# A change to a kernel

A Trainium2 kernel in raw Bass. Each change is traced through the code before it is run; then its result is given, and at the end why.

## The inputs

The reference program's inputs, by name, type and shape:

~~~text
x: float32 [2, 1024, 512]
ctx_1024: float32 [2, 2048, 512]
g_xattn: float32 [1]
g_ffn: float32 [1]
L0_xattn_cos: float32 [2048, 32]
L0_xattn_sin: float32 [2048, 32]
L0_xattn_ln_lat_g: float32 [512]
L0_xattn_ln_lat_b: float32 [512]
L0_xattn_ln_ctx_g: float32 [512]
L0_xattn_ln_ctx_b: float32 [512]
L0_xattn_Wq: float32 [512, 1024]
L0_xattn_Wkv: float32 [512, 2048]
L0_xattn_Wo: float32 [1024, 512]
L0_xattn_bo: float32 [512]
L0_ffn_rhs: float32 [512, 512]
~~~

## The kernel

This version passes the check below. Parts that the changes do not touch are left out, as marked.

~~~python
from contextlib import ExitStack
import concourse.bass as bass
from concourse import mybir
F32 = mybir.dt.float32
F32R = mybir.dt.float32r
BF16 = mybir.dt.bfloat16
ALU = mybir.AluOpType
ACT = mybir.ActivationFunctionType
AX = mybir.AxisListType
P = 128
BATCH = 2
NQ = 1024
NS = 2048
DIM = 512
HEADS = 16
DHEAD = 64
HALF = DHEAD // 2
INNER = HEADS * DHEAD
KT = DIM // P
CH = 512
CT = CH // P
QCH = BATCH * NQ // CH
CCH = BATCH * NS // CH
QUADS = HEADS // 4
PAIRS = HEADS // 2
ALLPAIRS = BATCH * PAIRS
STEPS = NS // P
OT = INNER // P
SUM_ROWS = P // 4
EPS = 1e-5
# ... lines 31 to 33 left out
INT8_MAX = 127.0
ROUND = 12582912.0
def flamingo_kernel(
# ... lines 37 to 43 left out
    sin_t: bass.AP,
    affines: bass.AP,
    wq: bass.AP,
    wkv: bass.AP,
# ... lines 48 to 53 stand in the diff
    k_scr = nc.dram_tensor("k_scr", (BATCH, QUADS, 4, P, NS), F32, kind="Internal").ap()
    v_scr = nc.dram_tensor("v_scr", (BATCH * NS, INNER), F32, kind="Internal").ap()
# ... lines 56 to 61 stand in the diff
        ident = sb("ident", [P, P])
        ident_bf = sb("ident_bf", [P, P], BF16)
        ones = sb("ones", [P, P])
        eps_col = sb("eps_col", [P, 1])
        gates = sb("gates", [P, 2])
        gate_tanh = sb("gate_tanh", [P, 2])
        with ExitStack() as early:
            esb, _, _ = tools(nc, early)
            w_stage = esb("w_stage", [P, 2, 2048])
            raw = esb("raw", [P, 2, CT, DIM])
            tok = esb("tok", [P, KT, CH])
        k_st = [sb("k_st0", [P, 2, NS], F32R)]
        q_st = [sb("q_st0", [P, 2, NQ], F32R)]
        v_st = [sb("v_st0", [P, STEPS, P])]
        o_raw = sb("o_raw", [P, NQ])
# ... lines 77 to 82 stand in the diff
                    for half in range(2):
                        row = a * DHEAD + half * HALF
                        sp.dma_start(k_st[slot][row:row + HALF, part, :].bitcast(F32),
                                     k_scr[b, quad, 2 * part + half, bass.ds((j + a) * HALF, HALF), :]
                                     ).then_inc(kqv_in[slot], 16)
            sp.dma_start(q_st[slot][:, :, :].bitcast(F32),
                         q_scr[b, bass.ds(pair * P, P), :, :]).then_inc(kqv_in[slot], 16)
            sp.dma_start(v_st[slot][:, :, :],
# ... lines 91 to 112 stand in the diff
        self.o_hi = sb("o_hi", [P, 2, OT, P], F32R)
        self.wo_hi = sb("wo_hi", [P, OT, DIM], F32R)
        self.wo_lo = sb("wo_lo", [P, OT, DIM], F32R)
        self.rhs_qt = sb("rhs_qt", [P, KT, DIM], BF16)
        self.scale_row = sb("scale_row", [P, DIM])
        self.bo_gated = sb("bo_gated", [P, DIM])
        self.o_raw = o_raw
        self.o_out = o_out
        self.recip = sb("recip", [P, NQ])
        self.sum_row = sb("sum_row", [P, CH])
        self.sum_sq = sb("sum_sq", [P, 2, 4, CH // P])
        self.sum_both = sb("sum_both", [P, 2, 2, CH // P])
# ... lines 125 to 130 stand in the diff
        self.sum_joined = sem("sum_joined")
        self.rec_made = sem("rec_made")
        self.rec_stored = [sem(f"rec_stored{i}") for i in range(2)]
        self.rec_in = [sem(f"rec_in{i}") for i in range(2)]
        self.o_copied = sem("o_copied")
        self.o_made = sem("o_made")
        self.o_stored = [sem(f"o_stored{i}") for i in range(2)]
class PairEnds:
    def __init__(self, late, sum_scr, rec_scr, o_scr):
        self.late, self.sum_scr, self.rec_scr, self.o_scr = late, sum_scr, rec_scr, o_scr
    def store_sums(self, sp, n, half):
        late = self.late
        sp.wait_ge(late.sum_copied, 2 * n + half + 1)
        sp.dma_start(self.sum_scr[n, half], late.sum_row[0:P:SUM_ROWS, :]).then_inc(late.sum_stored, 16)
    def load_sums(self, sp, n, half):
        late = self.late
# ... lines 147 to 150 left out
        late = self.late
# ... lines 152 to 155 left out
        late = self.late
# ... lines 157 to 161 left out
        late = self.late
# ... lines 163 to 167 left out
        late = self.late
# ... lines 169 to 177 left out
        late = self.late
# ... lines 179 to 185 left out
def tools(nc, ctx):
    def sb(name, shape, dt=F32):
        return ctx.enter_context(nc.sbuf_tensor(name, shape, dt))
    def ps(name, shape, dt=F32):
        return ctx.enter_context(nc.psum_tensor(name, shape, dt))
    def sem(name):
        return ctx.enter_context(nc.semaphore(name))
    return sb, ps, sem
def split_product(pe, acc, stationary, moving, waits=((), (), ())):
    terms = [(s, m) for a, b in ((0, 0), (1, 0), (0, 1))
             for s, m in zip(stationary[a], moving[b], strict=True)]
    for n, (s, m) in enumerate(terms):
        if n % KT == 0:
            for sem, value in waits[n // KT]:
# ... lines 200 to 208 stand in the diff
    moments = sb("moments", [P, CT, 6])
    spacer = sb("spacer", [P, 1])
# ... lines 211 to 220 left out
    with ExitStack() as latents_only:
        lsb, _, _ = tools(nc, latents_only)
# ... lines 223 to 232 left out
    k_lo = sb("k_lo", [P, 2, 2, CH], F32R)
    wkv_lo = sb("wkv_lo", [P, KT, 2 * INNER], F32R)
# ... lines 235 to 240 stand in the diff
    consts_set = sem("consts_set")
    ident_set = sem("ident_set")
# ... lines 243 to 270 left out
    ctx_rstd_made = sem("ctx_rstd_made")
    stat_stored = sem("stat_stored")
# ... lines 273 to 278 stand in the diff
    tok_lo_made = sem("tok_lo_made")
    q_summed = sem("q_summed")
# ... lines 281 to 308 left out
    block = ctx.enter_context(nc.Block())
    @block.sync
    def _(sp):
# ... lines 312 to 344 left out
        def load_stage(w):
# ... lines 346 to 357 left out
            else:
                row = (w - 2) * P
                for k in range(2):
                    sp.dma_start(w_stage[:, s, k * INNER:(k + 1) * INNER],
                                 wkv[row:row + P, k * INNER:(k + 1) * INNER]).then_inc(stage_in[s], 16)
        def store_q(n, m):
            g = MT * n + m
            s = g % QSLOT
            b, c0 = n * CH // NQ, n * CH % NQ
            for part, made, t in ((0, q_hi_made, q_hi), (1, q_lo_made, q_lo)):
# ... lines 368 to 373 stand in the diff
            sp.dma_start(raw[:, 0, t, :], x[t * P:(t + 1) * P, :]).then_inc(front_in[t], 16)
        load_stage(0)
        sp.dma_start(gains[:, :, :], affines).then_inc(gains_in, 16)
# ... lines 377 to 380 left out
        for n in range(QCH):
            for m in range(MT):
                store_q(n, m)
                if m == 0 and n + 2 < QCH:
                    load_chunk(n + 2, n % 2, chunk_rows(n + 2))
                if m == 0 and n + 2 >= QCH:
# ... lines 387 to 394 stand in the diff
                    load_rope(m // 2 - 1, m // 2 - 1, (m // 2 - 1) * CH)
        def store_v(c, t, tok0):
            sp.wait_ge(v_copied, CT * c + t + 1)
            sp.dma_start(v_scr[bass.ds(tok0 + t * P, P), :], v_out[:, t, :]).then_inc(v_stored[t], 16)
        def store_k(c, quad, b, s0, part):
            s = quad % 2
            made, t = ((k_hi_made, k_hi), (k_lo_made, k_lo))[part]
            sp.wait_ge(made, QUADS * c + quad + 1)
            for half in range(2):
                sp.dma_start(k_scr[b, quad, 2 * part + half, :, bass.ds(s0, CH)],
# ... lines 405 to 410 stand in the diff
                    store_k(c, j, b, s0, 0)
                    if order[order.index(("k", j)) + 1][0] == "k":
# ... lines 413 to 415 left out
                before = order[order.index(("v", j)) - 1]
                if before[0] == "k":
# ... lines 418 to 423 stand in the diff
            if ahead:
                load_rope(c + 2, slot, sp.snap(((c + 2) % 4) * CH))
# ... lines 426 to 429 left out
        for s in range(QSLOT):
            sp.wait_ge(q_stored[s], 32 * QCH * MT // QSLOT)
        for s in range(CT):
            sp.wait_ge(v_stored[s], 16 * (CCH - 2))
        for s in range(2):
# ... lines 435 to 440 stand in the diff
            sp.wait_ge(q_stored[s], 32 * QCH * MT // QSLOT)
        for s in range(2):
            sp.wait_ge(k_stored[s], 64 * CCH * QUADS // 2)
    @block.gpsimd
    def _(pool):
        pool.memset(ident[:, :], 0.0).then_inc(consts_set, 1)
        pool.memset(ident_bf[:, :], 0.0).then_inc(consts_set, 1)
        pool.memset(ones[:, :], 1.0).then_inc(consts_set, 1)
        pool.memset(eps_col[:, :], EPS).then_inc(consts_set, 1)
        pool.memset(eps_sq[:, :], EPS * EPS).then_inc(consts_set, 1)
        pool.wait_ge(consts_set, 5)
        for m in (ident, ident_bf):
            pool.affine_select(out=m[:, :], in_=m[:, :], compare_op=ALU.not_equal, fill=1.0, base=0,
                               pattern=[[-1, P]], channel_multiplier=1).then_inc(ident_set, 1)
        def split_wkv(w):
            pool.wait_ge(w_hi_made, w + 1)
            k = w - 2
            pool.tensor_tensor(wkv_lo[:, k, :], w_stage[:, w % WST, :], wkv_hi[:, k, :].bitcast(F32),
                               ALU.subtract).then_inc(wkv_lo_made, 1)
        for w in range(2, 6):
            split_wkv(w)
    @block.scalar
    def _(act):
# ... lines 464 to 471 left out
        def sqrt(n, part=CHUNK):
            tiles, _, meanvar_made, std_made, _, _ = part
            twice = isinstance(n, int) and n < QCH
            act.wait_ge(meanvar_made, turns_before(n, part) + 1)
            act.activation(std[:, tiles], meanvar[:, tiles, 1], ACT.Sqrt, bias=(eps_sq if twice else eps_col)[:, 0:1],
                           scale=1.0 + EPS if twice else 1.0).then_inc(std_made, 1)
        def affine(n):
# ... lines 479 to 481 left out
            for k in range(KT):
                act.wait_ge(turned, KT * n + k + 1)
                act.activation(tok[:, k, :], turn_ps[:, k, :], ACT.Identity, bias=gains[:, which + 1, k:k + 1],
                               scale=gains[:, which, k:k + 1]).then_inc(affine_made, 1)
# ... lines 486 to 488 left out
        def affine_columns(c, slot):
            act.wait_ge(scaled, c + 1)
# ... lines 491 to 496 stand in the diff
        act.dma_start(gates[:, 0:1], g_xattn.broadcast_to((P, 1))).then_inc(gates_in, 16)
        act.dma_start(gates[:, 1:2], g_ffn.broadcast_to((P, 1))).then_inc(gates_in, 16)
        act.wait_ge(consts_set, 5)
        act.activation(warm[:, 0:1], eps_col[:, :], ACT.Sqrt)
        for part in SINGLE:
# ... lines 502 to 506 left out
        for n in range(QCH):
            for m in range(MT):
# ... lines 509 to 512 left out
                act.activation(q_hi[:, g % QSLOT, :], proj_ps[:, g % 4, :], ACT.Copy).then_inc(q_hi_made, 1)
# ... lines 514 to 517 left out
                if m == 6 and n + 2 == QCH:
                    sqrt_rows(0, 0)
                if m == (4 if n == 0 else 3) and n + 1 < QCH:
# ... lines 521 to 526 stand in the diff
            if ahead:
                sqrt_rows(c + 1, 1 - slot)
            for what, j in order:
                if what == "k":
                    if isinstance(c, int) and c == 0 and j == 0:
                        act.wait_ge(q_summed, QCH * MT)
                        for s in range(QSLOT):
                            act.wait_ge(q_stored[s], 32 * QCH * MT // QSLOT)
                    act.wait_ge(k_summed, QUADS * c + j + 1)
# ... lines 536 to 541 stand in the diff
                act.wait_ge(v_summed, CT * c + j + 1)
                if not (isinstance(c, int) and c == 0):
                    act.wait_ge(v_stored[j], 16 * c)
                act.activation(v_out[:, j, :], banks(what, j, order), ACT.Copy).then_inc(v_copied, 1)
# ... lines 546 to 554 left out
    def _(dve):
        def measure(n, slot, part=CHUNK):
            tiles, moments_made, meanvar_made, _, _, _ = part
# ... lines 558 to 569 left out
        def normalise(n, slot, part=CHUNK):
# ... lines 571 to 578 left out
        def measure_rows(c, slot):
            dve.wait_ge(raw_in[0], 16 * (c + QCH // 2))
# ... lines 581 to 590 left out
        def invert_rows(c, slot):
            dve.wait_ge(ctx_std_made, c + 1)
            dve.reciprocal(stat[:, slot, 1, :], std[:, :]).then_inc(ctx_rstd_made, 1)
        def normalise_columns(c, slot):
            spread = [rows[:, slot, f:f + 1, :].broadcast_to((P, KT, CH)) for f in range(2)]
            dve.wait_ge(ctok_in[slot], 16 * (c // 2 + 1))
            dve.wait_ge(rows_in[slot], 32 * (c // 2 + 1))
# ... lines 598 to 603 stand in the diff
                part = slice(half * KT // 2, (half + 1) * KT // 2)
                dve.wait_ge(affine_made, KT * n + part.stop)
                last = dve.tensor_copy(tok_hi[:, slot, part, :], source[:, part, :])
            last.then_inc(tok_hi_made, 1)
            dve.wait_ge(tok_hi_made, n + 1)
            dve.tensor_tensor(tok_lo[:, slot, :, :], source[:, :, :], tok_hi[:, slot, :, :].bitcast(F32),
                              ALU.subtract).then_inc(tok_lo_made, 1)
        def wq_rest(w):
            dve.wait_ge(w_hi_made, w + 1)
            dve.tensor_tensor(wq_lo[:, w, :, :], w_stage[:, w, :].rearrange("p (t c) -> p t c", c=WQ_COLS),
                              wq_hi[:, w, :, :].bitcast(F32), ALU.subtract).then_inc(w_lo_made, 1)
        for i, part in enumerate(SINGLE):
# ... lines 616 to 623 left out
        for n in range(QCH):
            slot = (n + 1) % 2
            for m in range(MT):
                g = MT * n + m
                dve.wait_ge(q_hi_made, g + 1)
                dve.tensor_tensor(q_lo[:, g % QSLOT, :], proj_ps[:, g % 4, :],
                                  q_hi[:, g % QSLOT, :].bitcast(F32), ALU.subtract).then_inc(q_lo_made, 1)
                if (n, m) == (0, 0):
                    normalise(1, 1)
                if m == 5 and n + 2 < QCH:
# ... lines 634 to 639 stand in the diff
                    invert_rows(0, 0)
                if m == 1 and n + 1 == QCH:
# ... lines 642 to 644 left out
        def context_chunk(c, slot, ahead):
# ... lines 646 to 648 left out
            for j in range(QUADS):
# ... lines 650 to 652 left out
                for f, made in ((0, k_cos), (1, k_sin)):
                    last = dve.tensor_tensor(made[:, :, :], k_raw[:, s, :, :],
# ... lines 655 to 659 left out
                dve.tensor_tensor(k_rot[:, s, 0, :], k_cos[:, 0, :], k_sin[:, 1, :], ALU.subtract).then_inc(k_rotated, 1)
                dve.tensor_tensor(k_rot[:, s, 1, :], k_cos[:, 1, :], k_sin[:, 0, :], ALU.add).then_inc(k_rotated, 1)
# ... lines 662 to 666 left out
                dve.tensor_tensor(k_lo[:, s, :, :], k_rot[:, s, :, :], k_hi[:, s, :, :].bitcast(F32),
# ... lines 668 to 673 stand in the diff
                    tok_split(c + QCH + 1, 1 - slot, ctok[1 - slot])
# ... lines 675 to 680 left out
    def _(pe):
        def turn(n, slot):
            pe.wait_ge(normed, n)
            for k in range(KT):
# ... lines 685 to 688 left out
                last.then_inc(turned, 1)
# ... lines 690 to 720 left out
        def context_chunk(c, slot, ahead, order=IN_TURN):
# ... lines 722 to 748 left out
        with pe.Fori(0, CCH // 2 - 1) as i:
# ... lines 750 to 757 stand in the diff
    BATCHES = UNITS // BATCH_UNITS
    HALF_BATCHES = BATCHES // 2
    BANKS = 3
    ADDS = 2 * HALF_BATCHES - 1
    k_st.append(sb("k_st1", [P, 2, NS], F32R))
    q_st.append(sb("q_st1", [P, 2, NQ], F32R))
# ... lines 764 to 778 stand in the diff
    added = sem("added")
# ... lines 780 to 799 stand in the diff
        body(0, 0)
        body(1, 1)
        with eng.Fori(1, ALLPAIRS // 2 - 1) as i:
# ... lines 803 to 806 left out
    block = ctx.enter_context(nc.Block())
    @block.sync
    def _(sp):
        def load(n, slot, b, pair):
            quad, j = sp.snap(pair // 2), sp.snap((pair % 2) * 2)
            if not first(n, 2):
                sp.wait_ge(valued, BATCHES * (n - 1))
            load_pair(sp, slot, b, quad, j, pair)
        def after(n, where, before, loading=None):
            ends.store_sums(sp, n, 0)
            ends.load_sums(sp, n, 0)
            if before is not None:
                ends.store_output(sp, n - 1, 1, *before)
            ends.store_reciprocals(sp, n, 0)
            ends.load_reciprocals(sp, n, 0)
            if loading is not None:
                load(n + 2, *loading)
            ends.store_sums(sp, n, 1)
            ends.load_sums(sp, n, 1)
# ... lines 826 to 844 stand in the diff
                here, last, ahead = [(sp.snap((n + d) // PAIRS), sp.snap((n + d) % PAIRS)) for d in (0, -1, 2)]
                after(n, here, last, (slot,) + ahead)
        n = ALLPAIRS - 2
        after(n, (BATCH - 1, PAIRS - 2), (BATCH - 1, PAIRS - 3))
        for half in range(2):
            sp.wait_ge(late.o_stored[half], 16 * PAIRS)
        for t in range(2):
            sp.dma_start(late.o_in[:, t, :, :],
                         o_scr[0, :, t * P:(t + 1) * P].rearrange("(k p) n -> p k n", p=P)).then_inc(late.o_loaded[t], 16)
# ... lines 854 to 857 left out
    def _(pe):
        def scores(n, slot, b):
            if b == 0:
                pe.wait_ge(kqv_in[slot], KQV * (n // 2 + 1))
            for u in range(b * BATCH_UNITS, (b + 1) * BATCH_UNITS):
# ... lines 863 to 868 left out
                for t, (k_part, q_part) in enumerate(TERMS):
                    for a in range(2):
                        rows = slice(a * DHEAD, (a + 1) * DHEAD)
# ... lines 872 to 874 left out
        def values(n, slot, b):
# ... lines 876 to 878 left out
            for i in range(BATCH_UNITS):
                s = (b * BATCH_UNITS + i) % STEPS
                for a in range(2):
                    rows = slice(a * DHEAD, (a + 1) * DHEAD)
                    last = pe.matmul(value_ps[rows, :], v_st[slot][:, s, rows], prob[:, b % 2, i, a * CH:(a + 1) * CH],
                                     start=(s == 0), stop=(s == STEPS - 1))
            last.then_inc(valued, 1)
        def sums(n, half):
# ... lines 887 to 917 stand in the diff
                if b >= 1:
                    values(n, slot, b - 1)
                elif not first(n):
                    values(n - 1, 1 - slot, BATCHES - 1)
                if b == 1 and not first(n):
# ... lines 923 to 932 stand in the diff
    @block.scalar
    def _(act):
# ... lines 935 to 942 left out
        def copy_values(n, half):
# ... lines 944 to 946 left out
            act.activation(late.o_raw[:, half * CH:(half + 1) * CH], value_ps[:, :], ACT.Copy).then_inc(late.o_copied, 1)
        def copy_sums(n, half):
            act.wait_ge(summed, 2 * n + half + 1)
# ... lines 950 to 958 stand in the diff
                    copy_values(n - 1, 1)
                if b == HALF_BATCHES + 1:
                    copy_values(n, 0)
                if b == 2 and not first(n):
# ... lines 963 to 982 stand in the diff
        copy_values(ALLPAIRS - 1, 1)
# ... lines 984 to 1013 stand in the diff
            dve.tensor_scalar(tile, tile, CLIP_LOW, CLIP_HIGH, ALU.max, ALU.min).then_inc(clipped, 1)
        def add_probs(n, b):
            half, part = divmod(b, HALF_BATCHES)
# ... lines 1017 to 1020 left out
            if part == 0:
                if not first(n):
                    dve.wait_ge(summed, 2 * (n - 1) + half + 1)
                dve.tensor_tensor(total, halves[0], halves[1], ALU.add).then_inc(added, 1)
                return
            for j in range(2):
                dve.wait_ge(added, before + j)
                dve.tensor_tensor(total, total, halves[j], ALU.add).then_inc(added, 1)
        def pair(n, slot):
            for b in range(BATCHES):
                clip(n, b)
                add_probs(n, b)
                if b == 7 and not (isinstance(n, int) and n == ALLPAIRS - 1):
                    ends.reciprocals(dve, n, 0)
                if b == 1 and not first(n):
                    ends.normalise(dve, n - 1, 0)
                if b == 3 and not first(n):
# ... lines 1038 to 1056 stand in the diff
    TPB = NQ // P
    DEPTH = 5
    PEELED = TPB
    LAST = ALLPAIRS - 1
# ... lines 1061 to 1103 left out
    def first(t, k=1):
        return isinstance(t, int) and t < k
# ... lines 1106 to 1119 left out
    block = ctx.enter_context(nc.Block())
    @block.sync
    def _(sp):
        def load_x(t, s, row):
            if not first(t, 2):
                sp.wait_ge(biased, t - 1)
            sp.dma_start(x_in[:, s, :], x[bass.ds(row, P), :]).then_inc(x_loaded[s], 16)
        def turn(t, slots):
            b, col, row = sp.snap(t // TPB), sp.snap((t % TPB) * P), sp.snap((t - 1) * P)
            s = slots[0]
            if there(t) and not first(t, 2):
                sp.wait_ge(o_lo_made, t - 1)
                sp.dma_start(late.o_in[:, s, :, :],
                             o_scr[b, :, bass.ds(col, P)].rearrange("(k p) n -> p k n", p=P)
                             ).then_inc(late.o_loaded[s], 16)
            if there(t - 1):
                load_x(t - 1, slots[1], row)
            if isinstance(t, int) and t == 1:
                ends.store_sums(sp, LAST, 1)
            if isinstance(t, int) and t == 2:
                ends.load_sums(sp, LAST, 1)
            if isinstance(t, int) and t in (4, 5):
                for half in range(2):
                    (ends.store_reciprocals if t == 4 else ends.load_reciprocals)(sp, LAST, half)
            if isinstance(t, int) and t == TPB - 1:
                for half in range(2):
                    ends.store_output(sp, LAST, half, BATCH - 1, PAIRS - 1)
                for half in range(2):
                    sp.wait_ge(late.o_stored[half], 16 * ALLPAIRS)
        all_turns(sp, turn)
        for s in range(2):
            sp.wait_ge(res_stored[s], 16 * TILES // 2)
    @block.tensor
    def _(pe):
        def turn(t, slots):
            terms = []
            if there(t - 1):
# ... lines 1157 to 1160 left out
                terms = [(o[:, s, k, :], w[:, k, :]) for o, w in
                         ((late.o_hi, late.wo_hi), (late.o_hi, late.wo_lo), (o_lo, late.wo_hi)) for k in range(OT)]
            def attend(part):
# ... lines 1164 to 1169 stand in the diff
                s = slots[3]
                pe.wait_ge(int_made, t - 2)
                if not first(t - 3, 2):
# ... lines 1173 to 1176 left out
            if terms:
                pe.wait_ge(o_lo_made, t)
                attend(range(2 * OT, 3 * OT)).then_inc(attended, 1)
# ... lines 1180 to 1189 left out
    def _(act):
        def turn(t, slots):
            if there(t) and not first(t):
                s = slots[0]
                act.wait_ge(late.o_loaded[s], 16 * (t // 2 + 1))
                if not first(t, 2):
                    act.wait_ge(attended, t - 1)
                act.activation(late.o_hi[:, s, :, :], late.o_in[:, s, :, :], ACT.Copy).then_inc(late.o_hi_made, 1)
            if there(t - 2):
                s = slots[2]
                act.wait_ge(meanvar_made, t - 1)
                act.activation(std[:, s, :], meanvar[:, s, 1:2], ACT.Sqrt, bias=eps_col[:, 0:1]).then_inc(std_made, 1)
            if there(t - 3):
                s = slots[3]
                act.wait_ge(int_turned, t - 2)
                if not first(t - 3, 2):
                    act.wait_ge(multiplied, t - 4)
                act.activation(y_qt[:, s, :, :], turn_ps[:, s, 0:KT, :], ACT.Copy).then_inc(qt_copied, 1)
            if there(t - 2):
                s = slots[2]
                act.wait_ge(chain, CHAIN * (t - 1))
                if not first(t - 2, 2):
                    act.wait_ge(int_turned, t - 3)
                act.activation(y_int[:, s, :], y_clip[:, :], ACT.Identity, bias=unround[:, 0:1]).then_inc(int_made, 1)
            if there(t - 5):
                s = slots[5]
                row = act.snap((t - 5) * P)
                act.wait_ge(res_made, t - 4)
                act.dma_start(out[bass.ds(row, P), :], last_res[:, :] if is_last(t - 5) else res[:, s, :]
                              ).then_inc(res_stored[s], 16)
        act.wait_ge(unround_set, 1)
        act.activation(warm[:, :], eps_col[:, :], ACT.Sqrt)
        all_turns(act, turn)
# ... lines 1223 to 1282 left out
    def _(pool):
        def turn(t, slots):
            if there(t):
                s = slots[0]
                pool.wait_ge(late.o_hi_made, t + 1)
                pool.tensor_tensor(o_lo[:, s, :, :], late.o_in[:, s, :, :], late.o_hi[:, s, :, :].bitcast(F32),
                                   ALU.subtract).then_inc(o_lo_made, 1)
            if there(t - 1):
                s = slots[1]
                pool.wait_ge(x_loaded[s], 16 * ((t - 1) // 2 + 1))
                if not first(t - 1, 2):
                    pool.wait_ge(mid_made, t - 2)
                pool.tensor_tensor(x_bias[:, s, :], x_in[:, s, :], late.bo_gated[:, :], ALU.add).then_inc(biased, 1)
            if there(t - 4):
                s, s4 = slots[4], mid_slot(pool, t - 4)
                pool.wait_ge(z_made, t - 3)
                if not first(t - 4, 2) and not is_last(t - 4):
                    pool.wait_ge(res_stored[s], 16 * ((t - 4) // 2))
                pool.tensor_tensor(last_res[:, :] if is_last(t - 4) else res[:, s, :], z[:, s, :], x_mid[:, s4, :],
                                   ALU.add).then_inc(res_made, 1)
            if isinstance(t, int) and t == 5:
                for half in range(2):
                    ends.normalise(pool, LAST, half)
        pool.memset(unround[:, :], -ROUND).then_inc(unround_set, 1)
        all_turns(pool, turn)
def kernel(x, ctx_1024, g_xattn, g_ffn, L0_xattn_cos, L0_xattn_sin, L0_xattn_ln_lat_g, L0_xattn_ln_lat_b,
# ... lines 1309 to 1313 left out
    wkv = np.asarray(L0_xattn_Wkv)
    wk = wkv[:, :INNER].reshape(DIM, QUADS, 4, 2, HALF).transpose(0, 1, 3, 2, 4).reshape(DIM, INNER)
    affines = np.stack([np.asarray(v).reshape(KT, P) for v in (
        L0_xattn_ln_lat_g, L0_xattn_ln_lat_b, L0_xattn_ln_ctx_g, L0_xattn_ln_ctx_b)]).transpose(2, 0, 1)
    arrays = {
# ... lines 1319 to 1324 left out
        "sin_dram": np.asarray(L0_xattn_sin).T,
        "affines_dram": affines,
        "wq_dram": np.asarray(L0_xattn_Wq),
        "wkv_dram": np.concatenate([wk, wkv[:, INNER:]], axis=1),
# ... lines 1329 to 1334 stand in the diff
    args = [nc.dram_tensor(name, a.shape, mybir.dt.from_np(a.dtype), kind="ExternalInput").ap()
            for name, a in arrays.items()]
    result = nc.dram_tensor("out_dram", (BATCH * NQ, DIM), F32, kind="ExternalOutput").ap()
# ... lines 1338 to 1340 left out
~~~

## The check

Each version is built for the chip and then run in the instruction-level simulator with its race detector on. The run must end, and the outputs must be finite and agree with the reference within bounds. A version can fail by a data race, a semaphore race, a deadlock, NaN or inf, wrong values, a read of memory that it has not written, or a refusal by the build. The simulator fills memory that was never written with NaN and refuses most reads of bytes that still belong to an earlier tile.

## Change 1, to the kernel above

~~~diff
--- before.py
+++ after.py
@@ -48,6 +48,7 @@
     wo: bass.AP,
     bo: bass.AP,
     rhs_t: bass.AP,
+    rhs: bass.AP,
     out: bass.AP,
 ):
     q_scr = nc.dram_tensor("q_scr", (BATCH, INNER, 2, NQ), F32, kind="Internal").ap()
@@ -56,6 +57,9 @@
     sum_scr = nc.dram_tensor("sum_scr", (ALLPAIRS, 2, 4, CH), F32, kind="Internal").ap()
     rec_scr = nc.dram_tensor("rec_scr", (ALLPAIRS, 2, 2, CH), F32, kind="Internal").ap()
     stat_scr = nc.dram_tensor("stat_scr", (2 * CCH, CH), F32, kind="Internal").ap()
+    wo_scr = nc.dram_tensor("wo_scr", (2, INNER, DIM), F32, kind="Internal").ap()
+    rhs_scr = nc.dram_tensor("rhs_scr", (DIM, DIM), BF16, kind="Internal").ap()
+    scale_scr = nc.dram_tensor("scale_scr", (2, DIM), F32, kind="Internal").ap()
     o_scr = nc.dram_tensor("o_scr", (BATCH, INNER, NQ), F32, kind="Internal").ap()
     with ExitStack() as ctx:
         sb, _, sem = tools(nc, ctx)
@@ -77,6 +81,7 @@
         o_out = sb("o_out", [P, NQ])
         kqv_in = [sem(f"kqv_in{i}") for i in range(2)]
         v_stored = [sem(f"v_stored{i}") for i in range(CT)]
+        ready = Ready(sem, wo_scr, rhs_scr, scale_scr)
         def load_pair(sp, slot, b, quad, j, pair):
             for a in range(2):
                 for part in range(2):
@@ -91,22 +96,25 @@
                          v_scr[bass.ds(b * NS, NS), bass.ds(pair * P, P)].rearrange("(t p) d -> p t d", p=P)
                          ).then_inc(kqv_in[slot], 16)
         with ExitStack() as stage:
-            projections(nc, stage, x, context, context_t, stat_scr, cos_t, sin_t, affines, wq, wkv, q_scr, k_scr, v_scr,
+            projections(nc, stage, x, context, context_t, stat_scr, cos_t, sin_t, affines, wq, wkv, wo, rhs_t, rhs, q_scr, k_scr, v_scr,
                         ident, ident_bf, ones, eps_col, g_xattn, g_ffn, gates, gate_tanh, w_stage, raw, tok, load_pair,
-                        v_stored)
+                        v_stored, ready)
         with ExitStack() as scratch:
             ssb, _, _ = tools(nc, scratch)
-            rhs_raw = ssb("rhs_raw", [P, KT, DIM])
-            rhs_int = ssb("rhs_int", [P, KT, DIM], BF16)
-            diag = ssb("diag", [P, KT, P])
             bo_row = ssb("bo_row", [P, DIM])
         late = Late(sb, sem, o_raw, o_out)
         ends = PairEnds(late, sum_scr, rec_scr, o_scr)
         with ExitStack() as stage:
-            attention(nc, stage, load_pair, k_st, q_st, v_st, kqv_in, v_stored, late, ends, gate_tanh, wo, bo, rhs_t,
-                      rhs_raw, rhs_int, diag, bo_row, o_scr, ident, ident_bf, ones)
+            attention(nc, stage, load_pair, k_st, q_st, v_st, kqv_in, v_stored, late, ends, gate_tanh, bo, ready,
+                      bo_row, o_scr, ones)
         with ExitStack() as stage:
             output(nc, stage, x, o_scr, out, late, ends, gate_tanh, ident_bf, eps_col)
+class Ready:
+    def __init__(self, sem, wo_scr, rhs_scr, scale_scr):
+        self.wo_scr, self.rhs_scr, self.scale_scr = wo_scr, rhs_scr, scale_scr
+        self.wo_stored = sem("wo_stored")
+        self.rhs_stored = sem("rhs_stored")
+        self.scale_stored = sem("scale_stored")
 class Late:
     def __init__(self, sb, sem, o_raw, o_out):
         self.o_in = sb("o_in", [P, 2, OT, P])
@@ -125,6 +133,7 @@
         self.rec_sq = sb("rec_sq", [P, 2, 2, CH // P])
         self.o_loaded = [sem(f"o_loaded{i}") for i in range(2)]
         self.o_hi_made = sem("o_hi_made3")
+        self.prepared_in = sem("prepared_in")
         self.sum_copied = sem("sum_copied")
         self.sum_stored = sem("sum_stored")
         self.sum_in = [sem(f"sum_in{i}") for i in range(2)]
@@ -200,9 +209,9 @@
                 pe.wait_ge(sem, value)
         last = pe.matmul(acc, s, m, start=(n == 0), stop=(n == len(terms) - 1))
     return last
-def projections(nc, ctx, x, context, context_t, stat_scr, cos_t, sin_t, affines, wq, wkv, q_scr, k_scr, v_scr,
+def projections(nc, ctx, x, context, context_t, stat_scr, cos_t, sin_t, affines, wq, wkv, wo, rhs_t, rhs, q_scr, k_scr, v_scr,
                 ident, ident_bf, ones, eps_col, g_xattn, g_ffn, gates, gate_tanh, w_stage, raw, tok, load_pair,
-                v_stored):
+                v_stored, ready):
     sb, ps, sem = tools(nc, ctx)
     WST = 2
     gains = sb("gains", [P, 4, KT])
@@ -235,6 +244,15 @@
     rope = sb("rope", [P, 2, 2, CH])
     stat = sb("stat", [P, 2, 2, CT])
     rows = tok[:, :, :].rearrange("p (s f) c -> p s f c", s=2)
+    rhs_col = sb("rhs_col", [P, DIM])
+    rhs_amax = sb("rhs_amax", [P, KT])
+    rhs_scales = sb("rhs_scales", [P, 2, KT])
+    inv_row = sb("inv_row", [P, DIM])
+    rhs_int = sb("rhs_int", [P, DIM], BF16)
+    wo_raw, wo_hi, wo_lo, rhs_raw = [raw[:, 1, i, :] for i in range(4)]
+    wo_hi, wo_lo = wo_hi.bitcast(F32R), wo_lo.bitcast(F32R)
+    RHS_ROWS = DIM // OT
+    rhs_part = slice(0, RHS_ROWS)
     ctok = [w_stage[:, s, :].rearrange("p (k c) -> p k c", c=CH) for s in range(2)]
     proj_ps = ps("proj_ps", [P, 4, CH])
     turn_ps = ps("turn_ps", [P, KT, CH])
@@ -273,6 +291,18 @@
     rows_in = [sem(f"rows_in{i}") for i in range(2)]
     centred = sem("centred")
     scaled = sem("scaled")
+    rhs_col_in = sem("rhs_col_in")
+    rhs_amax_made = sem("rhs_amax_made")
+    rhs_scale_made = sem("rhs_scale_made")
+    rhs_inv_made = sem("rhs_inv_made")
+    inv_row_in = sem("inv_row_in")
+    wo_in = sem("wo_in")
+    rhs_in = sem("rhs_in")
+    wo_hi_made = sem("wo_hi_made")
+    wo_lo_made = sem("wo_lo_made")
+    rhs_scaled = sem("rhs_scaled")
+    rhs_rounded = sem("rhs_rounded")
+    rhs_made = sem("rhs_made")
     turned = sem("turned")
     affine_made = sem("affine_made")
     tok_hi_made = sem("tok_hi_made")
@@ -368,6 +398,29 @@
                 sp.wait_ge(made, g + 1)
                 sp.dma_start(q_scr[b, m * P:(m + 1) * P, part, c0:c0 + CH],
                              t[:, s, :].bitcast(F32)).then_inc(q_stored[s], 16)
+        def load_rhs_column(i):
+            if i:
+                sp.wait_ge(rhs_amax_made, i)
+            sp.dma_start(rhs_col[:, :], rhs_t.rearrange("(p t) k -> p t k", t=KT)[:, i, :]).then_inc(rhs_col_in, 16)
+        def store_scales():
+            sp.wait_ge(rhs_inv_made, 1)
+            sp.dma_start(ready.scale_scr.rearrange("f (p t) -> p f t", t=KT), rhs_scales[:, :, :]
+                         ).then_inc(ready.scale_stored, 16)
+        def load_inverses():
+            sp.wait_ge(ready.scale_stored, 16)
+            sp.dma_start(inv_row[:, :], ready.scale_scr[1:2, :].broadcast_to((P, DIM))).then_inc(inv_row_in, 16)
+        def load_piece(i, wo_row, rhs_row):
+            if isinstance(i, int) and i == 0:
+                sp.wait_ge(turned, KT * QCH)
+            else:
+                sp.wait_ge(rhs_made, i)
+            sp.dma_start(wo_raw, wo[bass.ds(wo_row, P), :]).then_inc(wo_in, 16)
+            sp.dma_start(rhs_raw[rhs_part, :], rhs[bass.ds(rhs_row, RHS_ROWS), :]).then_inc(rhs_in, 16)
+        def store_piece(i, wo_row, rhs_row):
+            sp.wait_ge(rhs_made, i + 1)
+            sp.dma_start(ready.wo_scr[0, bass.ds(wo_row, P), :], wo_hi.bitcast(F32)).then_inc(ready.wo_stored, 16)
+            sp.dma_start(ready.wo_scr[1, bass.ds(wo_row, P), :], wo_lo.bitcast(F32)).then_inc(ready.wo_stored, 16)
+            sp.dma_start(ready.rhs_scr[bass.ds(rhs_row, RHS_ROWS), :], rhs_int[rhs_part, :]).then_inc(ready.rhs_stored, 16)
         def chunk_rows(n):
             return x[n * CH:(n + 1) * CH, :]
         for t in range(0, CT, 2):
@@ -387,8 +440,19 @@
                     load_rows(n + 2 - QCH, (n + 2 - QCH) * CH)
                 if (n, m) in ((2, 5), (3, 1)):
                     load_columns(n - 2, n - 2, (n - 2) * CH)
+                if (n, m) in ((0, 3), (1, 0), (1, 4), (2, 0)):
+                    load_rhs_column((0, 1, 1, 2)[n] + (m == 4))
                 if (n, m) == (2, 7):
                     spread_stats(0, 0, 0)
+                if (n, m) == (2, 4):
+                    store_scales()
+                if (n, m) == (2, 6):
+                    load_inverses()
+                if (n, m) == (3, 3):
+                    load_piece(0, 0, 0)
+                if (n, m) == (3, 7):
+                    store_piece(0, 0, 0)
+                    load_piece(1, P, RHS_ROWS)
                 if n == 1 and m in (1, 3):
                     load_stage(4 + m // 2)
                 if n == 3 and m in (2, 4):
@@ -405,6 +469,7 @@
                              t[:, s, half, :].bitcast(F32)).then_inc(k_stored[s], 16)
         def context_chunk(c, slot, ahead, order=IN_TURN, following=True):
             row, tok2 = sp.snap(2 * c + 2), sp.snap((c + 2) * CH)
+            wo_row, rhs_row = [[sp.snap((c + i) * size) for i in (1, 2)] for size in (P, RHS_ROWS)]
             b, s0, tok0 = sp.snap(c // 4), sp.snap((c % 4) * CH), sp.snap(c * CH)
             for what, j in order:
                 if what == "k":
@@ -418,6 +483,9 @@
                     store_k(c, before[1], b, s0, 1)
                 if j == 0 and following:
                     spread_stats(c + 1, 1 - slot, row)
+                    store_piece(c + 1, wo_row[0], rhs_row[0])
+                if j == 0 and ahead:
+                    load_piece(c + 2, wo_row[1], rhs_row[1])
                 if j == 2 and ahead:
                     load_rows(c + 2, tok2)
                     load_columns(c + 2, slot, tok2)
@@ -435,6 +503,7 @@
             sp.wait_ge(k_stored[s], 64 * (CCH - 2) * QUADS // 2)
         sp.wait_ge(turned, KT * QCH)
         sp.wait_ge(tok_lo_made, QCH + CCH)
+        sp.wait_ge(ready.wo_stored, 32 * OT)
         load_pair(sp, 0, 0, 0, 0, 0)
         context_chunk(CCH - 1, 1, False, K_AHEAD, False)
         for s in range(QSLOT):
@@ -491,6 +560,11 @@
             for k in range(KT):
                 act.activation(ctok[slot][:, k, :], ctok[slot][:, k, :], ACT.Identity, bias=gains[:, 3, k:k + 1],
                                scale=gains[:, 2, k:k + 1]).then_inc(affine_made, 1)
+        def wo_high(i):
+            act.wait_ge(wo_in, 16 * (i + 1))
+            if not (isinstance(i, int) and i == 0):
+                act.wait_ge(ready.wo_stored, 32 * i)
+            act.activation(wo_hi, wo_raw, ACT.Copy).then_inc(wo_hi_made, 1)
         for t in range(1, CT, 2):
             act.dma_start(raw[:, 0, t, :], x[t * P:(t + 1) * P, :]).then_inc(front_in[t], 16)
         load_wq_piece()
@@ -521,6 +595,8 @@
                     affine(n + 1)
                 if m == 3 and n + 1 == QCH:
                     affine_columns(0, 0)
+                if m == 5 and n + 1 == QCH:
+                    wo_high(0)
                 if n < 2 and m in (4, 6):
                     split_weight(2 + 2 * n + (m == 6))
         def context_chunk(c, slot, ahead, order=IN_TURN):
@@ -536,6 +612,8 @@
                     if not (isinstance(c, int) and c == 0 and j < 2):
                         act.wait_ge(k_turning, QUADS * c + j - 1)
                     act.activation(k_raw[:, j % 2, :, :], banks(what, j, order), ACT.Copy).then_inc(k_copied, 1)
+                    if j == 0 and ahead:
+                        wo_high(c + 1)
                     if j == 2 and ahead:
                         affine_columns(c + 1, 1 - slot)
                     continue
@@ -598,6 +676,33 @@
             dve.tensor_tensor(ctok[slot], ctok[slot], spread[0], ALU.subtract).then_inc(centred, 1)
             dve.wait_ge(centred, c + 1)
             dve.tensor_tensor(ctok[slot], ctok[slot], spread[1], ALU.mult).then_inc(scaled, 1)
+        def rhs_column(i):
+            dve.wait_ge(rhs_col_in, 16 * (i + 1))
+            dve.tensor_reduce(rhs_amax[:, i:i + 1], rhs_col[:, :], AX.X, ALU.max,
+                              apply_absolute_value=True).then_inc(rhs_amax_made, 1)
+        def rhs_scale():
+            dve.wait_ge(rhs_amax_made, KT)
+            dve.tensor_scalar(rhs_scales[:, 0, :], rhs_amax[:, :], 1e-12, 1.0 / INT8_MAX, ALU.max,
+                              ALU.mult).then_inc(rhs_scale_made, 1)
+            dve.wait_ge(rhs_scale_made, 1)
+            dve.reciprocal(rhs_scales[:, 1, :], rhs_scales[:, 0, :]).then_inc(rhs_inv_made, 1)
+        def wo_low(i):
+            dve.wait_ge(wo_hi_made, i + 1)
+            dve.tensor_tensor(wo_lo, wo_raw, wo_hi.bitcast(F32), ALU.subtract).then_inc(wo_lo_made, 1)
+        def rhs_integers(i):
+            dve.wait_ge(rhs_in, 16 * (i + 1))
+            if isinstance(i, int) and i == 0:
+                dve.wait_ge(inv_row_in, 16)
+            dve.tensor_tensor(rhs_raw[rhs_part, :], rhs_raw[rhs_part, :], inv_row[rhs_part, :], ALU.mult
+                              ).then_inc(rhs_scaled, 1)
+            dve.wait_ge(rhs_scaled, i + 1)
+            dve.tensor_scalar(rhs_raw[rhs_part, :], rhs_raw[rhs_part, :], ROUND, ROUND + INT8_MAX, ALU.add, ALU.min
+                              ).then_inc(rhs_rounded, 1)
+            dve.wait_ge(rhs_rounded, i + 1)
+            if not (isinstance(i, int) and i == 0):
+                dve.wait_ge(ready.rhs_stored, 16 * i)
+            dve.tensor_scalar(rhs_int[rhs_part, :], rhs_raw[rhs_part, :], ROUND - INT8_MAX, ROUND, ALU.max, ALU.subtract
+                              ).then_inc(rhs_made, 1)
         def tok_split(n, slot, source):
             slot_read(dve, n)
             for half in range(2):
@@ -634,6 +739,14 @@
                     measure(n + 2, n % 2)
                 if m == 6 and n + 2 < QCH:
                     normalise(n + 2, n % 2)
+                if (n, m) in ((0, 7), (1, 2), (1, 6), (2, 2)):
+                    rhs_column((0, 1, 1, 2)[n] + (m == 6))
+                if (n, m) == (2, 3):
+                    rhs_scale()
+                if n + 1 == QCH and m == 6:
+                    wo_low(0)
+                if n + 1 == QCH and m == 7:
+                    rhs_integers(0)
                 if m == 5 and n + 2 == QCH:
                     measure_rows(0, 0)
                 if m == 6 and n + 2 == QCH:
@@ -668,6 +781,8 @@
                                   ALU.subtract).then_inc(k_lo_made, 1)
                 if j == 0 and ahead:
                     invert_rows(c + 1, 1 - slot)
+                    wo_low(c + 1)
+                    rhs_integers(c + 1)
                 if j == 1 and ahead:
                     normalise_columns(c + 1, 1 - slot)
                 if j == 2 and ahead:
@@ -750,8 +865,8 @@
             for slot in (1, 0):
                 context_chunk(2 * i + 2 - slot, slot, True)
         context_chunk(CCH - 1, 1, False, K_AHEAD)
-def attention(nc, ctx, load_pair, k_st, q_st, v_st, kqv_in, v_stored, late, ends, gate_tanh, wo, bo, rhs_t,
-              rhs_raw, rhs_int, diag, bo_row, o_scr, ident, ident_bf, ones):
+def attention(nc, ctx, load_pair, k_st, q_st, v_st, kqv_in, v_stored, late, ends, gate_tanh, bo, ready,
+              bo_row, o_scr, ones):
     sb, ps, sem = tools(nc, ctx)
     BATCH_UNITS = 4
     UNITS = 2 * STEPS
@@ -764,15 +879,9 @@
     v_st.append(sb("v_st1", [P, STEPS, P]))
     prob = sb("prob", [P, 2, BATCH_UNITS, 2 * CH])
     prob_sum = sb("prob_sum", [P, 2, 2, 2, CH])
-    wo_raw = sb("wo_raw", [P, 2, DIM])
-    rhs_amax = sb("rhs_amax", [P, KT])
-    rhs_scale = sb("rhs_scale", [P, KT])
-    rhs_inv = sb("rhs_inv", [P, KT])
     score_ps = ps("score_ps", [P, BANKS, 2, CH])
     value_ps = ps("value_ps", [P, CH])
     sum_ps = ps("sum_ps", [P, CH])
-    rhs_ps = sum_ps[:, :].bitcast(BF16).rearrange("p (k t c) -> p k t c", k=KT // 2, t=KT)
-    row_ps = sum_ps[:, 0:DIM]
     scored = sem("scored")
     exped = sem("exped")
     clipped = sem("clipped")
@@ -780,20 +889,8 @@
     valued = sem("valued")
     summed = sem("summed")
     bo_in = sem("bo_in")
-    wo_in = sem("wo_in")
-    wo_hi_made = sem("wo_hi_made")
-    wo_lo_made = sem("wo_lo_made")
-    rhs_in = sem("rhs_in")
-    rhs_step = sem("rhs_step")
-    diag_made = sem("diag_made")
-    rhs_turned = sem("rhs_turned")
-    rhs_copied = sem("rhs_copied")
-    row_made = sem("row_made")
-    row_copied = sem("row_copied")
     KQV = 16 * 10
     TERMS = ((0, 0), (1, 0), (0, 1))
-    WO_PIECES = OT // 2
-    WO_BATCHES = (1, 3, 4, 5)
     def first(n, k=1):
         return isinstance(n, int) and n < k
     def all_pairs(eng, body):
@@ -826,19 +923,23 @@
             ends.store_output(sp, n, 0, *where)
             ends.store_reciprocals(sp, n, 1)
             ends.load_reciprocals(sp, n, 1)
+        def load_prepared():
+            sp.wait_ge(ready.wo_stored, 32 * OT)
+            sp.wait_ge(ready.rhs_stored, 16 * OT)
+            sp.wait_ge(ready.scale_stored, 16)
+            sp.dma_start(bo_row[:, :], bo.broadcast_to((P, DIM))).then_inc(bo_in, 16)
+            for part, tile in ((0, late.wo_hi), (1, late.wo_lo)):
+                sp.dma_start(tile[:, :, :].bitcast(F32), ready.wo_scr[part].rearrange("(t p) n -> p t n", p=P)
+                             ).then_inc(late.prepared_in, 16)
+            sp.dma_start(late.rhs_qt[:, :, :], ready.rhs_scr.rearrange("(t p) n -> p t n", p=P)
+                         ).then_inc(late.prepared_in, 16)
+            sp.dma_start(late.scale_row[:, :], ready.scale_scr[0:1, :].broadcast_to((P, DIM))).then_inc(late.prepared_in, 16)
         for s in range(CT):
             sp.wait_ge(v_stored[s], 16 * CCH)
-        sp.dma_start(bo_row[:, :], bo.broadcast_to((P, DIM))).then_inc(bo_in, 16)
-        sp.dma_start(rhs_raw[:, :, :], rhs_t.rearrange("(t p) k -> p t k", p=P)).then_inc(rhs_in, 16)
-        for w in range(WO_PIECES):
-            if w == 1:
-                load(1, 1, 0, 1)
-            if w:
-                sp.wait_ge(wo_lo_made, w)
-            sp.dma_start(wo_raw[:, :, :],
-                         wo[2 * w * P:(2 * w + 2) * P, :].rearrange("(t p) n -> p t n", p=P)).then_inc(wo_in, 16)
-        for n in range(2):
-            after(n, (0, n), (0, n - 1) if n else None, (n, 0, n + 2))
+        load(1, 1, 0, 1)
+        after(0, (0, 0), None, (0, 0, 2))
+        load_prepared()
+        after(1, (0, 1), (0, 0), (1, 0, 3))
         with sp.Fori(1, ALLPAIRS // 2 - 1) as i:
             for slot in range(2):
                 n = 2 * i + slot
@@ -887,31 +988,12 @@
             pe.wait_ge(added, ADDS * (2 * n + half + 1))
             if not (first(n) and half == 0):
                 pe.wait_ge(late.sum_copied, 2 * n + half)
-            if first(n, 2) and not first(n) and half == 0:
-                pe.wait_ge(row_copied, 1)
             for j in range(2):
                 for a in range(2):
                     row = (2 * j + a) * SUM_ROWS
                     last = pe.matmul(sum_ps[row:row + SUM_ROWS, :], ones[:, 0:SUM_ROWS], prob_sum[:, half, j, a, :],
                                      start=True, stop=True)
             last.then_inc(summed, 1)
-        def turn_rhs(part):
-            pe.wait_ge(late.sum_copied, 2)
-            if part == 0:
-                pe.wait_ge(rhs_step, KT + 2 + 3 * KT)
-            else:
-                pe.wait_ge(rhs_copied, 1)
-            for k in range(KT // 2):
-                for t in range(KT):
-                    rows = slice((part * KT // 2 + k) * P, (part * KT // 2 + k + 1) * P)
-                    last = pe.transpose(rhs_ps[:, k, t, :], rhs_int[:, t, rows], ident_bf[:, :])
-            last.then_inc(rhs_turned, 1)
-        def spread_scales():
-            pe.wait_ge(diag_made, KT)
-            pe.wait_ge(rhs_copied, 2)
-            for t in range(KT):
-                last = pe.matmul(row_ps[:, t * P:(t + 1) * P], ones[:, :], diag[:, t, :], start=True, stop=True)
-            last.then_inc(row_made, 1)
         def pair(n, slot):
             for b in range(BATCHES):
                 scores(n, slot, b)
@@ -923,10 +1005,6 @@
                     sums(n - 1, 1)
                 if b == HALF_BATCHES + 1:
                     sums(n, 0)
-                if isinstance(n, int) and n == 1 and b in (2, 3):
-                    turn_rhs(b - 2)
-                if isinstance(n, int) and n == 1 and b == 4:
-                    spread_scales()
         all_pairs(pe, pair)
         values(ALLPAIRS - 1, 1, BATCHES - 1)
         sums(ALLPAIRS - 1, 1)
@@ -950,9 +1028,6 @@
             if not (first(n) and half == 0):
                 act.wait_ge(late.sum_stored, 16 * (2 * n + half))
             act.activation(late.sum_row[:, :], sum_ps[:, :], ACT.Copy).then_inc(late.sum_copied, 1)
-        def copy_rhs(part):
-            act.wait_ge(rhs_turned, part + 1)
-            act.activation(late.rhs_qt[:, part * KT // 2:(part + 1) * KT // 2, :], rhs_ps, ACT.Copy).then_inc(rhs_copied, 1)
         def pair(n, slot):
             for b in range(BATCHES):
                 if b == 1 and not first(n):
@@ -963,20 +1038,10 @@
                     copy_sums(n - 1, 1)
                 if b == HALF_BATCHES + 2:
                     copy_sums(n, 0)
-                if isinstance(n, int) and n == 1 and b in (3, 4):
-                    copy_rhs(b - 3)
-                if isinstance(n, int) and n == 1 and b == 5:
-                    act.wait_ge(row_made, 1)
-                    act.activation(late.scale_row[:, :], row_ps, ACT.Copy).then_inc(row_copied, 1)
                 exps(n, b)
-                if isinstance(n, int) and n == 0 and b in WO_BATCHES:
-                    w = WO_BATCHES.index(b)
-                    act.wait_ge(wo_in, 16 * (w + 1))
-                    act.activation(late.wo_hi[:, 2 * w:2 * w + 2, :], wo_raw[:, :, :], ACT.Copy).then_inc(wo_hi_made, 1)
-                if isinstance(n, int) and n == 0 and b == 7:
-                    act.wait_ge(rhs_step, KT + 1)
-                    for t in range(KT):
-                        act.activation(diag[:, t, :], ident[:, :], ACT.Copy, scale=rhs_scale[:, t:t + 1]).then_inc(diag_made, 1)
+                if isinstance(n, int) and n == ALLPAIRS - 2 and b == 6:
+                    act.wait_ge(bo_in, 16)
+                    act.activation(late.bo_gated[:, :], bo_row[:, :], ACT.Copy, scale=gate_tanh[:, 0:1])
         all_pairs(act, pair)
         act.wait_ge(late.o_loaded[0], 16)
         act.activation(late.o_hi[:, 0, :, :], late.o_in[:, 0, :, :], ACT.Copy).then_inc(late.o_hi_made, 1)
@@ -984,30 +1049,6 @@
         copy_sums(ALLPAIRS - 1, 1)
     @block.vector
     def _(dve):
-        def quantise_rhs(k):
-            if k in (3, 5, 7, 9):
-                t = (k - 3) // 2
-                if t == 0:
-                    dve.wait_ge(rhs_in, 16)
-                dve.tensor_reduce(rhs_amax[:, t:t + 1], rhs_raw[:, t, :], AX.X, ALU.max,
-                                  apply_absolute_value=True).then_inc(rhs_step, 1)
-            if k == 11:
-                dve.wait_ge(rhs_step, KT)
-                dve.tensor_scalar(rhs_scale[:, :], rhs_amax[:, :], 1e-12, 1.0 / INT8_MAX, ALU.max,
-                                  ALU.mult).then_inc(rhs_step, 1)
-                dve.wait_ge(rhs_step, KT + 1)
-                dve.reciprocal(rhs_inv[:, :], rhs_scale[:, :]).then_inc(rhs_step, 1)
-            if k in range(12, 12 + 3 * KT):
-                op, t = divmod(k - 12, KT)
-                row = rhs_raw[:, t, :]
-                dve.wait_ge(rhs_step, KT + 2 if op == 0 else KT + 3 + (op - 1) * KT + t)
-                if op == 0:
-                    made = dve.tensor_scalar(row, row, rhs_inv[:, t:t + 1], ROUND, ALU.mult, ALU.add)
-                elif op == 1:
-                    made = dve.tensor_scalar(row, row, ROUND + INT8_MAX, ROUND - INT8_MAX, ALU.min, ALU.max)
-                else:
-                    made = dve.tensor_scalar(rhs_int[:, t, :], row, ROUND, None, ALU.subtract)
-                made.then_inc(rhs_step, 1)
         def clip(n, b):
             tile = prob[:, b % 2, :, :]
             dve.wait_ge(exped, UNITS * n + (b + 1) * BATCH_UNITS)
@@ -1038,19 +1079,7 @@
                     ends.reciprocals(dve, n - 1, 1)
                 if b == 5 and not first(n):
                     ends.normalise(dve, n - 1, 1)
-                if first(n):
-                    for k in range(3):
-                        quantise_rhs(3 * b + k)
         all_pairs(dve, pair)
-    @block.gpsimd
-    def _(pool):
-        pool.wait_ge(bo_in, 16)
-        pool.tensor_scalar(late.bo_gated[:, :], bo_row[:, :], gate_tanh[:, 0:1], None, ALU.mult)
-        for w in range(WO_PIECES):
-            rows = slice(2 * w, 2 * w + 2)
-            pool.wait_ge(wo_hi_made, w + 1)
-            pool.tensor_tensor(late.wo_lo[:, rows, :], wo_raw[:, :, :], late.wo_hi[:, rows, :].bitcast(F32),
-                               ALU.subtract).then_inc(wo_lo_made, 1)
 def output(nc, ctx, x, o_scr, out, late, ends, gate_tanh, ident_bf, eps_col):
     sb, ps, sem = tools(nc, ctx)
     TILES = BATCH * NQ // P
@@ -1164,6 +1193,8 @@
                 for n in part:
                     last = pe.matmul(wo_ps[:, slots[1], :], *terms[n], start=(n == 0), stop=(n == 3 * OT - 1))
                 return last
+            if first(t - 1) and terms:
+                pe.wait_ge(late.prepared_in, 64)
             if terms:
                 attend(range(0, 2 * OT))
             if there(t - 3):
@@ -1329,6 +1360,7 @@
         "wo_dram": np.asarray(L0_xattn_Wo),
         "bo_dram": np.asarray(L0_xattn_bo).reshape(1, DIM),
         "rhs_t_dram": np.asarray(L0_ffn_rhs).T,
+        "rhs_dram": np.asarray(L0_ffn_rhs),
     }
     arrays = {name: np.ascontiguousarray(a) for name, a in arrays.items()}
     nc = bacc.Bacc("TRN2", target_bir_lowering=False, num_devices=1)
~~~

### Trace

1. Inventory, in diff order.
 - Signature, DRAM scratch: new input `rhs`; `wo_scr`, `rhs_scr`, `scale_scr`; class `Ready` with three semaphores. Scratch shrinks to `bo_row`; `prepared_in` joins `Late`.
 - Projections, space: new `rhs_col`, `rhs_amax` [P,4], `rhs_scales`, `inv_row`, `rhs_int`; `wo_raw`, `wo_hi`, `wo_lo`, `rhs_raw` are the four tiles of `raw[:, 1]`.
 - SP: `load_rhs_column`, `store_scales`, `load_inverses`, `load_piece`, `store_piece`, called at fixed (n, m) and per context chunk; a wait on `wo_stored` before `load_pair`.
 - ACT: `wo_high`. DVE: `rhs_column`, `rhs_scale`, `wo_low`, `rhs_integers`.
 - Attention: PE, ACT, DVE and Pool preparation goes; `load_prepared` and an ACT `bo_gated` come. Output: PE waits `prepared_in` for 64. Host: `rhs_dram`.

2. Does `raw[:, 1]` still hold latents when piece 0 lands? `load_piece(0, 0, 0)` waits `turned` for KT*QCH = 16, the last transposed tile of chunk 3, and `load_rows` uses `raw_in[0]`. The wait closes it.

3. Piece ring. Piece i's load waits `rhs_made` for i; that increment is the last DVE instruction of piece i-1, behind `wo_low(i-1)`, which itself waited for ACT's `wo_hi_made`. `wo_high(i)` waits `wo_stored` for 32*i, two stores of 16 per piece, and `rhs_integers(i)` waits `rhs_stored` for 16*i.
 First trips: piece 0 loads at (3,3), is split at (3,5) and (3,6), rounded at (3,7) and stored at (3,7); piece 1 then loads. Middle, c = 3: ACT and DVE treat piece 4, loaded in chunk 2; SP stores piece 4 and loads piece 5. Last: piece 7 is stored in chunk 6 if the left-out loop lines give chunk 6 `following` without `ahead` on SP; those lines are not printed. Every wait points to an earlier chunk or an earlier item of the same chunk, so no cycle appears.

4. Does `load_pair` overwrite pieces? `early` has been closed, so in stack order `v_st0` (8192 bytes) takes the bytes of `raw[:, 1]`: `k_st0` covers the 16384 of `w_stage` and `q_st0` the 8192 of `raw[:, 0]`. The new `sp.wait_ge(ready.wo_stored, 32 * OT)` is 256, all eight pieces of `wo`; `rhs_raw`'s last read precedes `rhs_made` 8, which the last store awaited. Closed.

5. Which columns of the scales are loaded? The SP test is `(n, m) in ((0, 3), (1, 0), (1, 4), (2, 0))` with the index `(0, 1, 1, 2)[n] + (m == 4)`.
 - (0,3): 0 + 0 = 0.
 - (1,0): 1 + 0 = 1.
 - (1,4): 1 + 1 = 2.
 - (2,0): the tuple's entry at 2 is 1, plus 0, gives 1.
 Column 3 is never loaded; column 1 is loaded twice.

6. DVE does likewise: `((0, 7), (1, 2), (1, 6), (2, 2))` with `(0, 1, 1, 2)[n] + (m == 6)` gives 0, 1, 2, 1. The writes go to `rhs_amax` columns 0, 1, 2 and 1. Column 3 has no other writer in the printed code.

7. Are the waits of the fourth trip still sound? SP: `load_rhs_column(1)` waits `rhs_amax_made` for only 1. The reader of the third column ran on DVE at (1,6); could the DMA overwrite under it? `store_q(2, 0)` precedes on SP and waits `q_lo_made` for 17, issued by DVE behind (1,6); VectorE is strict FIFO, so that side is ordered.
 DVE at (2,2): `dve.wait_ge(rhs_col_in, 16 * (i + 1))` with i = 1 is 32. By then `rhs_col_in` is at least 48, since (1,6) waited for 48. The fourth load takes it from 48 to 64, and nobody waits for 64. So DVE reads `rhs_col` while the fourth DMA may be writing it.

8. Does some other wait order that read? DVE at (2,2) has waited `q_hi_made` for 19. ACT may wait there for older q stores, which are other DMAs, issued before this load. The Trainium skill's DMA page says that two DMAs through one queue are not ordered in completion and that the full increment alone shows the data landed. No printed line carries the fourth load's completion to DVE, so the write of `rhs_col` and the `tensor_reduce` read are unordered on every schedule.

9. Next, `rhs_scale()` at (2,3): `rhs_amax_made` reaches 4 through the repeated column, so there is no hang. Then `dve.tensor_scalar(rhs_scales[:, 0, :], rhs_amax[:, :], ...)` reads column 3, which nothing wrote. Could old bytes lie there? `rhs_amax` is allocated after `rope` and `stat`, and `stat` is already live in the query phase, so it lies above the latents-only region; the column holds the simulator's NaN. This second fault comes after step 7's read on DVE. Its consequence would be bad scales for one output column in four.

10. Remaining places, briefly.
 - `store_scales` and `inv_row` agree: row p*KT+t of `rhs_t` lands at that offset, and the row is broadcast over the partitions.
 - `rhs_int`: add and min, then max and subtract, clip to ±127 in 64 partitions from 0; legal for VectorE.
 - Removed waits on `row_copied` and `rhs_copied` guarded `sum_ps` sharing, which is gone with `rhs_ps` and `row_ps`.
 - `bo_row` overlays `late.o_in`; ACT reads it at n = 14, b = 6. SP's `store_sums(14, 1)` needs `sum_copied` 30, from ACT at n = 15, b = 2, before the `o_in` load. Ordered.
 - `load_prepared` issues four DMAs into `prepared_in`, total 64, and PE waits 64 at t = 1. Consistent.

11. Weighing. Two certain faults come from one wrong index tuple: the unordered read of `rhs_col` at (2,2) and the read of unwritten `rhs_amax[:, 3]` at (2,3). The race is met first in DVE order and depends on no schedule. The forecast is a failure, reported as a data race on `rhs_col` between the fourth column's DMA and the `tensor_reduce`; the unwritten read would be the next report.

Verdict before the run: it fails with a data race (chance of passing: 3 in 100).

### Result

The version failed with a data race.

~~~text
RaceCondition: Single-core race (core 0)
READ(rhs_col) without proper synchronization with prior op WRITE(rhs_col) that updates rhs_col_in to 64, but this READ only waited on rhs_col_in >= 48. The prior op is SDMA packets on HWDGE queue of SP (qSPDynamicHW) engines 0,1,2,3,4,5,6,7,8,9,10,11,12,13,14,15 (#55 on engine 0).
Prior Instruction I-155 :  SP DMACopy wait:S[rhs_amax_made]>=1 out=[dt.float32@rhs_col_set:[[512, 128], [1, 512]]] in=[dt.float32@rhs_t_dram_set+512:[[2048, 128], [1, 512]]] queue=qSPDynamicHW mode=Copy oob_is_err=True cce_op=AluOpType.bypass single_packet=False ant_dge_precooked=True  update:S[rhs_col_in]+=16
Current Instruction I-1346 : DVE TensorReduce wait:S[rhs_col_in]>=32 out=[dt.float32@rhs_amax_set+1:[[4, 128], [1, 1]]] in=[dt.float32@rhs_col_set:[[512, 128], [1, 512]]] op=AluOpType.max axis=AxisListType.X apply_absolute_value=True  update:S[rhs_amax_made]++1
~~~

## Trying a fix

Steps 5 to 8 found this fault. I-155 is the fourth load, `load_rhs_column(1)`, taking `rhs_col_in` to 64; I-1346 is the repeated `rhs_column(1)`, waiting only 32 though 48 was seen. Both tuples must yield 3 at n = 2, which also fills the column of step 9.

~~~diff
--- before.py
+++ after.py
@@ -442,5 +442,5 @@
                     load_columns(n - 2, n - 2, (n - 2) * CH)
                 if (n, m) in ((0, 3), (1, 0), (1, 4), (2, 0)):
-                    load_rhs_column((0, 1, 1, 2)[n] + (m == 4))
+                    load_rhs_column((0, 1, 3)[n] + (m == 4))
                 if (n, m) == (2, 7):
                     spread_stats(0, 0, 0)
@@ -741,5 +741,5 @@
                     normalise(n + 2, n % 2)
                 if (n, m) in ((0, 7), (1, 2), (1, 6), (2, 2)):
-                    rhs_column((0, 1, 1, 2)[n] + (m == 6))
+                    rhs_column((0, 1, 3)[n] + (m == 6))
                 if (n, m) == (2, 3):
                     rhs_scale()
~~~

Both sides now run columns 0, 1, 2, 3. The fourth load waits `rhs_amax_made` for 3, reached at DVE (1,6), and its reader waits `rhs_col_in` for 64, so no cycle arises and `rhs_amax` is full before `rhs_scale`. No count total or space changes. The remaining risk is a second fault that the early race hid, in the piece ring, its left-out loop lines or the `bo_row` overlay; the trace found those ordered, so a pass is likely. Chance of passing: 88 in 100.

The patched version passed the check.

The run confirms that the two index lines were enough: the race is gone and no further fault showed in the simulator; the patched version was not run on a chip. The patch cures the fault, since each of the four columns is now loaded and reduced once. It gives up no overlap and no part of the change. No run tested either hunk alone, and the unwritten column was never reported separately.

## Why change 1 failed

The deciding rule is in the Trainium skill's DMA page: a DMA's data has landed only when its full increment has arrived, so a wait met by earlier loads says nothing of a later one.

Before the change one load brought in all of `rhs_t`, and `dve.wait_ge(rhs_in, 16)` covered it. The index `t = (k - 3) // 2` then took each of the four columns once.

A chip would be harmed: the read may take stale data into column 1, and by the code column 3 of `rhs_amax` is read with no writer on any schedule.

The trace in hindsight. The forecast of a data race was right, and steps 5 to 8 decided it. The message shows only the fourth trip; the columns of the other trips follow from the code.

The second fault, column 3 of `rhs_amax` unwritten at `rhs_scale()`, was not reached, because the race stopped the run first; the patched version writes that column. That it held NaN before the patch rests on an inferred allocation order.

Step 2 rests on left-out lines for the PE calls of `turn`, which raises `turned`, and for the body of `load_rows`; step 3 rests on the left-out calls of `context_chunk`. The patched version keeps both, and the simulator accepted them.

To carry over. Where an unrolled schedule picks an index from a tuple by loop counter, evaluate the expression for every trip. Where each element is meant to be handled once, check that each index comes once and in the order that the semaphore thresholds computed from it assume. Here the repeated index yields a wait that is already met and an element that is never written.
